# A change to a kernel

A Trainium2 kernel in Tile for eight cores. Each change is traced through the code before it is run; then its result is given, and at the end why.

## The inputs

From the reference program:

~~~python
kernel_name = 'mk_decoder_preln_d1_seqx_r8_5079a6'
~~~

The reference program's inputs, by name, type and shape, before any split over the cores:

~~~text
x: bfloat16 [64, 64, 128]
ctx_1024: bfloat16 [64, 64, 128]
L0_attn_A: bfloat16 [128, 128]
L0_attn_B: bfloat16 [128, 128]
L0_attn_W_in: bfloat16 [128, 128]
L0_attn_b_in: bfloat16 [128]
L0_attn_W_gate: bfloat16 [128, 128]
L0_attn_b_gate: bfloat16 [128]
L0_attn_W_out: bfloat16 [128, 128]
L0_attn_b_out: bfloat16 [128]
L0_xattn_igate_w: bfloat16 [4, 384]
L0_xattn_igate_b: bfloat16 [4]
L0_xattn_fgate_w: bfloat16 [4, 384]
L0_xattn_fgate_b: bfloat16 [4]
L0_xattn_out_w: bfloat16 [128]
L0_ffn_gate_w: bfloat16 [2, 128]
L0_ffn_w1: bfloat16 [2, 128, 512]
L0_ffn_b1: bfloat16 [2, 512]
L0_ffn_w2: bfloat16 [2, 512, 128]
L0_ffn_b2: bfloat16 [2, 128]
L0_ffn_sw1: bfloat16 [128, 512]
L0_ffn_sb1: bfloat16 [512]
L0_ffn_sw2: bfloat16 [512, 128]
L0_ffn_sb2: bfloat16 [128]
~~~

## The kernel

This version passes the check below.

~~~python
import numpy as np
import ml_dtypes
import concourse.bass as bass
import concourse.tile as tile
from concourse import mybir
from contextlib import ExitStack
F32 = mybir.dt.float32
BF16 = mybir.dt.bfloat16
AF = mybir.ActivationFunctionType
OP = mybir.AluOpType
AX = mybir.AxisListType
ET = mybir.EngineType
NOSYNC = mybir.DependencyInfo(mybir.DependencyClass.NoSync, mybir.DependencyReason.DATA)
PASSES = 5
TOL = 2.0 ** -6
RG = [list(range(8))]
RS32 = float(1 / np.sqrt(32.0))
def input_shard_spec():
    s = (("core_a", "core_b", "hbm"), None, None)
    return {"x": s, "ctx_1024": s}
def tables():
    bf = ml_dtypes.bfloat16
    e = np.zeros((128, 16, 2, 64), np.float32)
    for r in range(4):
        for k in range(16):
            e[32 * r + k, k, r % 2] = 1.0
    selb = np.zeros((128, 8, 4), np.float32)
    for j in range(2):
        for b in range(8):
            for k in range(2):
                selb[32 * j + 2 * b + k, b, 2 * k + j] = 1.0
    mask = np.zeros((128, 2, 32), np.float32)
    for t in range(64):
        for l in range(2):
            for c in range(32):
                if t > 2 * c + l:
                    mask[t, l, c] = mask[64 + t, l, c] = -30000.0
    hm = np.zeros((128, 4), np.float32)
    hb = np.zeros((128, 128), np.float32)
    for h in range(4):
        hm[32 * h:32 * h + 32, h] = 1.0
        hb[32 * h:32 * h + 32, 32 * h:32 * h + 32] = 1.0 / 32
    selg = np.zeros((128, 2, 128), np.float32)
    for gate in range(2):
        for dup in range(2):
            for j in range(2):
                for k in range(16):
                    selg[(1 - gate) * 4 + 2 * (k % 2) + j, gate, 64 * dup + 32 * j + k] = 1.0
    w4 = np.zeros((128, 8, 130), np.float32)
    for r in range(4):
        w4[:, :, 32 * r:32 * r + 2] = 1.0 / 128
    e = np.concatenate([e.reshape(128, 2048), w4.reshape(128, 1040)], 1)
    small = np.concatenate([mask.reshape(128, 64), selb.reshape(128, 32), hm, hb, selg.reshape(128, 256)], 1)
    return np.eye(128).astype(bf), np.ascontiguousarray(small.astype(bf)), np.ascontiguousarray(e.astype(bf))
class Ctx:
    pass
def kernel(tc, ins, outs):
    nc = tc.nc
    K = Ctx()
    K.tc, K.nc = tc, nc
    K.ins = {k: v[tuple(slice(None) for _ in v.shape)] for k, v in ins.items()}
    K.out = outs[0][:, :, :]
    with ExitStack() as es:
        K.es = es
        K.P = es.enter_context(tc.sbuf_pool(name="main", bufs=1))
        K.pp = es.enter_context(tc.psum_pool(name="ps", bufs=1))
        K.sb = lambda shape, dt, name: K.P.tile(shape, dt, name=name)
        with tc.manual_schedule(engines={ET.PE, ET.Activation, ET.DVE, ET.Pool, ET.SP}):
            with tc.psum_pool(name="ps1", bufs=1) as K.pq:
                load_all(K)
                pre_scan(K)
                scan(K, prep_items(K))
            K.y = [K.sb([128, 2, 128], BF16, "y%d" % h) for h in range(2)]
            post_psum(K)
            post(K, True)
            flag = nc.values_load(K.flag[0:1, 0:1], min_val=0, max_val=128)
            with tc.If(flag != 128):
                sequential_scan(K)
                for f in K.qre:
                    f()
                post(K, False)
            send(K)
def load_all(K):
    nc, ins, sb = K.nc, K.ins, K.sb
    V, G = nc.vector, nc.gpsimd
    id_np, small_np, e_np = tables()
    id_d = nc.inline_tensor(id_np, "idt")
    small_d = nc.inline_tensor(small_np, "smallt")
    e_d = nc.inline_tensor(e_np, "et")
    K.x_t = sb([128, 2, 2, 128], BF16, "x_t")
    K.W5 = sb([128, 5, 128], BF16, "W5")
    K.I16t = sb([128, 128], BF16, "I16t")
    K.I16 = K.I16t[:]
    K.small = sb([128, small_np.shape[1]], BF16, "small")
    K.T1t = sb([128, 3088], BF16, "T1")
    K.T1 = K.T1t[:, 0:2048].rearrange("p (k j s) -> p k j s", k=16, j=2)
    K.bcol = sb([128, 2], BF16, "bcol")
    K.rows = sb([12, 128], BF16, "rows")
    K.rows4 = sb([4, 128], BF16, "rows4")
    K.binr = sb([1, 128], BF16, "binr")
    K.gw8 = sb([8, 384], BF16, "gw8")
    K.g8 = sb([8, 1], BF16, "g8")
    K.gf3 = sb([3, 128], BF16, "gf3")
    K.ctx_t = sb([128, 4, 128], BF16, "ctx_t")
    K.ctx2 = sb([128, 8, 128], BF16, "ctx2")
    K.outw = sb([128, 128], BF16, "outw")
    K.w1 = sb([128, 3, 512], BF16, "w1")
    K.w2 = sb([128, 3, 4, 128], BF16, "w2")
    W5 = K.W5
    d, a, g = nc.sync.dma_start, nc.scalar.dma_start, nc.gpsimd.dma_start
    d(out=K.x_t[:], in_=ins["x"].flatten_outer_dims().rearrange("(h p l) d -> p h l d", h=2, l=2))
    a(out=K.I16t[:], in_=id_d[:])
    d(out=W5[:, 1, :], in_=ins["L0_attn_W_gate"])
    a(out=W5[:, 0, :], in_=ins["L0_attn_W_in"])
    d(out=W5[:, 2, :], in_=ins["L0_attn_B"])
    d(out=W5[:, 3, :], in_=ins["L0_attn_A"])
    g(out=K.bcol[:, 0:1], in_=ins["L0_attn_b_in"].unsqueeze(1))
    g(out=K.bcol[:, 1:2], in_=ins["L0_attn_b_gate"].unsqueeze(1))
    d(out=K.binr[:], in_=ins["L0_attn_b_in"].unsqueeze(0))
    d(out=K.ctx_t[:], in_=ins["ctx_1024"].flatten_outer_dims().rearrange("(g p) d -> p g d", p=128))
    d(out=K.gw8[0:4, :], in_=ins["L0_xattn_igate_w"])
    d(out=K.gw8[4:8, :], in_=ins["L0_xattn_fgate_w"])
    d(out=W5[:, 4, :], in_=ins["L0_attn_W_out"])
    d(out=K.gf3[0:2, :], in_=ins["L0_ffn_gate_w"])
    d(out=K.gf3[2:3, :], in_=ins["L0_xattn_out_w"].unsqueeze(0))
    d(out=K.g8[0:4, :], in_=ins["L0_xattn_igate_b"].unsqueeze(1))
    d(out=K.g8[4:8, :], in_=ins["L0_xattn_fgate_b"].unsqueeze(1))
    d(out=K.rows4[0:1, :], in_=ins["L0_attn_b_out"].unsqueeze(0))
    d(out=K.small[:], in_=small_d[:])
    d(out=K.rows4[1:3, :], in_=ins["L0_ffn_b2"])
    d(out=K.rows4[3:4, :], in_=ins["L0_ffn_sb2"].unsqueeze(0))
    for q in range(2):
        d(out=K.ctx2[64 * q:64 * q + 64], in_=ins["ctx_1024"].rearrange("b s d -> s b d"))
    d(out=K.outw[:], in_=ins["L0_xattn_out_w"].unsqueeze(0).broadcast_to([128, 128]))
    d(out=K.rows[0:8, :], in_=ins["L0_ffn_b1"].rearrange("e (c p) -> (e c) p", p=128))
    d(out=K.rows[8:12, :], in_=ins["L0_ffn_sb1"].rearrange("(c p) -> c p", p=128))
    d(out=K.T1t[:], in_=e_d[:])
    d(out=K.w1[:, 2, :], in_=ins["L0_ffn_sw1"])
    d(out=K.w2[:, 2], in_=ins["L0_ffn_sw2"].rearrange("(c p) d -> p c d", p=128))
    d(out=K.w1[:, 0:2, :], in_=ins["L0_ffn_w1"].rearrange("e d h -> d e h"))
    for e in range(2):
        d(out=K.w2[:, e], in_=ins["L0_ffn_w2"][e].rearrange("(c p) d -> p c d", p=128))
    b = K.small
    K.MASK = b[:, 0:64]
    K.SELB = b[:, 64:96].rearrange("p (b h) -> p b h", b=8)
    K.HM = b[:, 96:100]
    K.HB = b[:, 100:228]
    K.SELG = b[:, 228:484].rearrange("p (g r) -> p g r", g=2)
    K.cst = sb([128, 8], F32, "cst")
    V.memset(K.cst[:, 0:1], 1e-5)
    V.memset(K.cst[:, 1:2], 1.0)
    V.memset(K.cst[:, 2:3], float(np.log(1e-8)))
    V.memset(K.cst[:, 3:7], -0.5)
    K.mones = sb([1, 256], BF16, "mones")
    V.memset(K.mones[:], -1.0)
    K.zrow = sb([1, 128], BF16, "zrow")
    V.memset(K.zrow[:], 0.0)
    K.ones = sb([128, 256], BF16, "ones")
    V.memset(K.ones[0:4], 1.0)
    K.AVG = sb([128, 128], BF16, "AVG")
    V.memset(K.AVG[:], 1.0 / 128)
    K.cp = [sb([128, 2, 4, 33], BF16, "cp%d" % h) for h in range(2)]
    K.v2 = [[sb([128, 2, 2, 33], BF16, "v2_%d_%d" % (s, i)) for i in range(2)] for s in range(4)]
    for h in range(2):
        V.memset(K.cp[h][:, :, :, 0:1], 0.0)
    for s in range(4):
        for i in range(2):
            V.memset(K.v2[s][i][:, :, :, 0:1], 0.0)
    K.kz = sb([128, 8, 2, 2, 64], BF16, "kz")
    K.vaug = sb([128, 8, 2, 2, 66], BF16, "vaug")
    K.wpad = [sb([128, 8 * 130], BF16, "wpad%d" % i)[:] for i in range(4)] + [K.T1t[:, 2048:3088]]
    K.ahl = sb([128, 64], BF16, "ahl")
    K.Mn = sb([128, 2, 32], BF16, "Mn")
    K.esr = sb([128, 2, 32], BF16, "esr")
    K.cs = sb([128, 65], F32, "cs")
    K.onesf = sb([128, 64], F32, "onesf")
    V.memset(K.kz[:].rearrange("p b k j t -> p (b k j t)"), 0.0)
def fl(t):
    return t.rearrange("d l b c -> d (l b c)")
def v4(t):
    return t.rearrange("d (l b c) -> d l b c", l=2, b=4)
def pre_scan(K):
    nc, pp, sb = K.nc, K.pp, K.sb
    V, S, T, G = nc.vector, nc.scalar, nc.tensor, nc.gpsimd
    I16, W5 = K.I16, K.W5
    K.mv1 = sb([128, 4, 2], F32, "mv1")
    r1 = sb([128, 4], F32, "r1")
    bns = sb([128, 4, 6], F32, "bns")
    xn = sb([128, 4, 128], BF16, "xn")
    K.xc = sb([128, 4, 128], BF16, "xc")
    xv = K.x_t[:].rearrange("p h l d -> p (h l) d")
    for h in range(2):
        for g in (2 * h, 2 * h + 1):
            V.bn_stats(bns[:, g, :], xv[:, g, :])
        for g in (2 * h, 2 * h + 1):
            V.bn_aggr(K.mv1[:, g, :], bns[:, g, :])
        V.tensor_scalar(r1[:, 2 * h:2 * h + 2], K.mv1[:, 2 * h:2 * h + 2, 1], 1e-5, None, OP.add)
        G.tensor_tensor(r1[:, 2 * h:2 * h + 2], r1[:, 2 * h:2 * h + 2], K.cst[:, 3:5], OP.pow)
    for i in (2, 3, 0, 1):
        G.memset(K.wpad[i].bitcast(F32), 0.0)
    G.memset(K.vaug[:].rearrange("p b k j t -> p (b k j t)").bitcast(F32), 0.0)
    for j in range(2):
        G.memset(K.vaug[64 * j:64 * j + 64, :, :, j, 64:65], 1.0)
    G.memset(K.Mn[:], 0.0)
    G.memset(K.onesf[:], 1.0)
    G.memset(K.cs[:, 0:1], 0.0)
    K.ow1 = sb([128, 128], F32, "ow1")
    pW = [pp.tile([128, 128], BF16, name="pWa", tag="X0"), K.pq.tile([128, 128], BF16, name="pWb", tag="p2")]
    pW2 = pp.tile([128, 128], BF16, name="pW2", tag="X1")
    pW3 = K.pq.tile([128, 128], BF16, name="pW3", tag="p3")
    pP = [K.pq.tile([128, 128], F32, name="pP%d" % i, tag="p%d" % i) for i in range(2)]
    WT = sb([128, 2, 128], BF16, "WT")
    wgb = sb([128, 2, 128], BF16, "wgb")
    WinTn = sb([128, 128], BF16, "WinTn")
    K.At = sb([128, 128], BF16, "At")
    hbg = sb([128, 1], F32, "hbg")
    bgh = sb([128, 1], F32, "bgh")
    bu = sb([128, 1], F32, "bu")
    T.transpose(pW[0][:], W5[:, 1, :], I16)
    T.transpose(pW2[:], W5[:, 0, :], I16)
    T.transpose(pW[1][:], W5[:, 2, :], I16)
    S.mul(hbg[:], K.bcol[:, 1:2], 0.5)
    S.copy(WT[:, 0], pW[0][:])
    S.mul(WinTn[:], pW2[:], -1.0)
    S.copy(WT[:, 1], pW[1][:])
    T.matmul(pP[0][:], lhsT=W5[:, 0, :], rhs=WT[:, 0], start=True, stop=True)
    pB = pp.tile([128, 2], F32, name="pB", tag="X1")
    T.matmul(pB[:, 0:1], lhsT=WT[:, 0, :], rhs=K.bcol[:, 0:1], start=True, stop=True)
    T.matmul(pP[1][:], lhsT=W5[:, 0, :], rhs=WT[:, 1], start=True, stop=True)
    T.matmul(pB[:, 1:2], lhsT=WT[:, 1, :], rhs=K.bcol[:, 0:1], start=True, stop=True)
    T.transpose(pW3[:], W5[:, 3, :], I16)
    pG = [K.pq.tile([128, 256], F32, name="pG%d" % h, tag="p%d" % h) for h in range(2)]
    pI = [K.pq.tile([128, 256], F32, name="pI%d" % h, tag="p%d" % (2 + h)) for h in range(2)]
    S.copy(wgb[:, 0], pP[0][:])
    S.copy(wgb[:, 1], pP[1][:])
    S.activation(bgh[:], pB[:, 0:1], AF.Identity, scale=0.5, bias=hbg[:])
    pT = [pp.tile([128, 2, 128], BF16, name="pT%d" % h, tag="Q%d" % h) for h in range(2)]
    K.xnT = [sb([128, 256], BF16, "xnT%d" % h) for h in range(2)]
    K.tg = [sb([128, 2, 4, 32], BF16, "tg%d" % h) for h in range(2)]
    K.g1 = [sb([128, 2, 4, 32], BF16, "g1_%d" % h) for h in range(2)]
    K.whi = [[sb([128, 4, 32], BF16, "whi%d%d" % (h, l)) for l in range(2)] for h in range(2)]
    K.cnat = [sb([128, 2, 4, 32], BF16, "cnat%d" % h) for h in range(2)]
    K.vnat = [sb([128, 2, 4, 32], BF16, "vnat%d" % h) for h in range(2)]
    K.pU = [None, None]
    for h in range(2):
        for l in range(2):
            g = 2 * h + l
            V.tensor_scalar(xn[:, g, :], xv[:, g, :], K.mv1[:, g, 0:1], r1[:, g:g + 1], OP.subtract, OP.mult)
            T.transpose(pT[h][:, l, :], xn[:, g, :], I16)
        S.copy(K.xnT[h][:], pT[h][:].rearrange("d l p -> d (l p)"))
        if h == 0:
            T.matmul(pI[0][:], lhsT=K.binr[:], rhs=K.mones[:], start=True, stop=False)
            S.mul(K.At[:], pW3[:], 0.5)
    V.tensor_scalar(K.xc[:, 0, :], xv[:, 0, :], K.mv1[:, 0, 0:1], None, OP.subtract)
    V.tensor_scalar(K.xc[:, 1, :], xv[:, 1, :], K.mv1[:, 1, 0:1], None, OP.subtract)
    K.pU = [[pp.tile([128, 4, 32], F32, name="pU%d%d" % (h, l), tag="XQ"[l] + str(h)) for l in range(2)] for h in range(2)]
    def umm(h):
        for l in range(2):
            T.matmul(K.pU[h][l][:].rearrange("d b c -> d (b c)"), lhsT=wgb[:, 1, :], rhs=K.xnT[h][:, 128 * l:128 * l + 128], start=True, stop=False)
    for h in range(2):
        T.matmul(pG[h][:], lhsT=wgb[:, 0, :], rhs=K.xnT[h][:], start=True, stop=True)
        if h:
            T.matmul(pI[h][:], lhsT=K.binr[:], rhs=K.mones[:], start=True, stop=False)
        T.matmul(pI[h][:], lhsT=WinTn[:], rhs=K.xnT[h][:], start=False, stop=True)
        if h == 0:
            umm(0)
    S.copy(bu[:], pB[:, 1:2])
    for h in range(2):
        if h:
            umm(1)
        for l in (1, 0):
            cs = slice(128 * l, 128 * l + 128)
            S.activation(K.tg[h][:, l].rearrange("d b c -> d (b c)"), pG[h][:, cs], AF.Tanh, scale=0.5, bias=bgh[:])
            V.scalar_tensor_tensor(K.cp[h][:, l, :, 1:33], K.tg[h][:, l], 1.0, pI[h][:, cs].rearrange("d (b c) -> d b c", c=32), OP.subtract, OP.mult)
            if l:
                T.matmul(K.pU[h][0][:], lhsT=K.At[:], rhs=K.cp[h][:, 1, :, 0:32], start=False, stop=True)
            else:
                T.matmul(K.pU[h][1][:], lhsT=K.At[:], rhs=K.cp[h][:, 0, :, 1:33], start=False, stop=True)
        V.tensor_scalar(K.g1[h][:], K.tg[h][:], 1.0, None, OP.add)
    K.bu = bu
def scan(K, items):
    nc, P, pp = K.nc, K.P, K.pp
    V, S, T, G = nc.vector, nc.scalar, nc.tensor, nc.gpsimd
    slot = 0
    for p in range(PASSES):
        last = p == PASSES - 1
        for l in range(2):
            for s in range(4):
                h, bs = s // 2, slice(2 * (s % 2), 2 * (s % 2) + 2)
                cur, prv = K.v2[s][p % 2], K.v2[s][(p + 1) % 2]
                if p == 0 and l == 0:
                    if s % 2 == 0:
                        tha = P.tile([128, 4, 32], BF16, name="tha", tag="tha%d" % h)
                        S.activation(tha[:], K.pU[h][0][:], AF.Tanh, bias=K.bu[:])
                        V.tensor_scalar(K.whi[h][1][:], K.pU[h][1][:], K.bu[:], None, OP.add)
                        S.activation(K.whi[h][0][:], K.pU[h][0][:], AF.Identity, bias=K.bu[:])
                    th = tha[:, bs]
                else:
                    pst = K.pq.tile([128, 2, 32], F32, name="ps", tag="p%d" % s)
                    ps = pst[:]
                    T.matmul(ps, lhsT=K.I16, rhs=K.whi[h][l][:, bs], start=True, stop=False)
                    rhs = (K.vnat[h][:, 0, bs] if last else cur[:, 0, :, 1:33]) if l else prv[:, 1, :, 0:32]
                    T.matmul(ps, lhsT=K.At[:], rhs=rhs, start=False, stop=True)
                    tht = P.tile([128, 2, 32], BF16, name="th", tag="th%d" % s)
                    th = tht[:]
                    K.last_tanh = S.activation(th, ps, AF.Tanh)
                if last:
                    V.tensor_tensor(K.vnat[h][:, l, bs], th, K.g1[h][:, l, bs], OP.mult)
                else:
                    V.tensor_tensor(cur[:, l, :, 1:33], th, K.g1[h][:, l, bs], OP.mult)
                if slot >= 6 and items and not (last and l):
                    items.pop(0)()
                slot += 1
    for it in items:
        it()
def prep_items(K):
    nc, pp, sb, tc = K.nc, K.pp, K.sb, K.tc
    V, S, T, G = nc.vector, nc.scalar, nc.tensor, nc.gpsimd
    I16 = K.I16
    L = []
    def item(f):
        L.append(f)
    K.WoT = sb([128, 128], BF16, "WoT")
    K.CWoT = sb([128, 128], BF16, "CWoT")
    wm = sb([128, 1], F32, "wm")
    xv = K.x_t[:].rearrange("p h l d -> p (h l) d")
    cb = sb([1, 128], BF16, "cb")
    bm = sb([1, 1], F32, "bm")
    ctxT = sb([128, 512], BF16, "ctxT")
    wg = sb([128, 3, 16], F32, "wg")
    K.colT = sb([128, 12], F32, "colT")
    gb = sb([128, 2], F32, "gb")
    K.gc = sb([128, 2, 64], F32, "gc")
    gd = sb([128, 4], F32, "gd")
    K.gdh = sb([128, 2], BF16, "gdh")
    owc = sb([128, 1], BF16, "owc")
    pms = sb([128, 1], F32, "pms")
    rv = sb([128, 8], BF16, "rv")
    cm = sb([128, 8, 2, 2], F32, "cm")
    ow1 = K.ow1
    c2v = K.ctx2[:].rearrange("p b (k j d) -> p b k j d", k=2, j=2)
    owv = ow1[:].rearrange("p (k j d) -> p k j d", k=2, j=2)
    va = K.vaug
    st = {}
    def a1():
        st["pK"] = pp.tile([128, 4, 128], BF16, name="pK", tag="Q1")
        for g in range(2):
            T.transpose(st["pK"][:, g, :], K.ctx_t[:, g, :], I16)
        S.copy(ctxT[:, 0:256], st["pK"][:, 0:2].rearrange("d g p -> d (g p)"))
    def a2():
        for g in range(2, 4):
            T.transpose(st["pK"][:, g, :], K.ctx_t[:, g, :], I16)
    def a3():
        pg = pp.tile([128, 3, 16], BF16, name="pg", tag="Q0")
        for j in range(3):
            T.transpose(pg[:, j, 0:8], K.gw8[:, j * 128:(j + 1) * 128], I16[0:8, 0:8])
        S.copy(ctxT[:, 256:512], st["pK"][:, 2:4].rearrange("d g p -> d (g p)"))
        S.copy(wg[:, :, 0:8], pg[:, :, 0:8])
        G.tensor_tensor(wg[:, 1, 0:8], wg[:, 1, 0:8], wg[:, 2, 0:8], OP.add)
    def wcopy(i):
        gate, part = i % 2, i // 2
        for j in range(2):
            c0 = (1 - gate) * 4 + j
            dst = K.wpad[i].rearrange("p (b x) -> p b x", b=8)[:, :, 0:128].rearrange("p b (u j q) -> p b u j q", u=2, j=2)
            G.tensor_copy(dst[:, :, :, j, 0:2], wg[:, part, c0:c0 + 3:2].unsqueeze(1).unsqueeze(1).to_broadcast([128, 8, 2, 2]))
    def a4():
        G.tensor_scalar(ow1[:], K.outw[:], 1.0, None, OP.add)
        wcopy(2)
        wcopy(3)
    def a5():
        pWo = pp.tile([128, 128], BF16, name="pWo", tag="Q0")
        T.transpose(pWo[:], K.W5[:, 4, :], I16)
        S.activation(K.WoT[:], pWo[:], AF.Copy, scale=0.5, accum_out=wm[:])
        for i in (0, 1):
            wcopy(i)
    def a5b():
        V.scalar_tensor_tensor(K.CWoT[:], wm[:].to_broadcast([128, 128]), -1.0 / 128, K.WoT[:], OP.mult, OP.add)
    def a6():
        pf = pp.tile([128, 16], BF16, name="pf", tag="Q1")
        T.transpose(pf[:, 0:3], K.gf3[:], I16[0:3, 0:3])
        S.copy(gd[:, 0:3], pf[:, 0:3])
        S.copy(owc[:], pf[:, 2:3])
        G.tensor_tensor(gd[:, 0:1], gd[:, 0:1], gd[:, 1:2], OP.subtract)
        G.tensor_copy(K.gdh[:, 0:1], gd[:, 0:1])
        G.tensor_tensor(K.gdh[:, 1:2], gd[:, 0:1], K.gdh[:, 0:1], OP.subtract)
    def a7():
        pB2 = pp.tile([128, 2], F32, name="pB2", tag="X1")
        for gate in range(2):
            T.matmul(pB2[:, gate:gate + 1], lhsT=K.SELG[0:8, gate, :], rhs=K.g8[:], start=True, stop=True)
        S.copy(gb[:], pB2[:])
    def a8():
        pm = pp.tile([128, 1], F32, name="pm", tag="Q0")
        T.matmul(pm[:], lhsT=K.HB, rhs=owc[:], start=True, stop=True)
        V.scalar_tensor_tensor(gd[:, 3:4], owc[:], 1.0, pm[:], OP.mult, OP.subtract)
        V.tensor_scalar(rv[:, 0:4], K.HM, 1.0 / 32, None, OP.mult)
        V.tensor_scalar(rv[:, 4:8], K.HM, gd[:, 3:4], 1.0 / 128, OP.mult, OP.mult)
    def kzc(h):
        def f():
            hs = slice(32 * h, 32 * h + 32)
            V.tensor_copy(K.kz[hs, :, h // 2, h % 2, :], ctxT[hs, :].rearrange("d (b t) -> d b t", b=8))
        return f
    def gcm(gate, half):
        def f():
            if half == 0:
                st.setdefault("pgc", {})[gate] = pp.tile([128, 64], F32, name="pgc%d" % gate, tag="X%d" % gate)
            for b in range(4 * half, min(4 * half + 4, 8)):
                T.matmul(st["pgc"][gate][:], lhsT=K.wpad[2 + gate][:, b * 128:b * 128 + 128], rhs=ctxT[:, b * 64:b * 64 + 64], start=b == 0, stop=b == 7)
            if half == 2:
                S.activation(K.gc[:, gate, :], st["pgc"][gate][:], AF.Identity, bias=gb[:, gate:gate + 1])
        return f
    def vals():
        pv = pp.tile([128, 8, 2, 2], F32, name="pv", tag="X1")
        rvv = rv[:].rearrange("p (a k j) -> p a k j", a=2, k=2)
        for j in range(2):
            for b in range(8):
                T.matmul(pv[64 * j:64 * j + 64, b], lhsT=ctxT[:, b * 64:b * 64 + 64], rhs=rvv[:, :, :, j], start=True, stop=True)
        S.copy(cm[:], pv[:])
        for j in range(2):
            js = slice(64 * j, 64 * j + 64)
            G.tensor_copy(va[js, :, :, j, 65], cm[js, :, 1, :])
            for k in range(2):
                G.tensor_tensor(va[js, :, k, j, 0:32], c2v[js, :, k, j, :], cm[js, :, 0, k].unsqueeze(2).to_broadcast([64, 8, 32]), OP.subtract)
                G.tensor_tensor(va[js, :, k, j, 32:64], va[js, :, k, j, 0:32], owv[js, k, j, :].unsqueeze(1).to_broadcast([64, 8, 32]), OP.mult)
    def xcs():
        for h in range(2):
            V.tensor_copy(K.cnat[h][:], K.cp[h][:, :, :, 1:33])
    def nms():
        V.tensor_scalar(K.xc[:, 2, :], xv[:, 2, :], K.mv1[:, 2, 0:1], None, OP.subtract)
    def nms2():
        V.tensor_scalar(K.xc[:, 3, :], xv[:, 3, :], K.mv1[:, 3, 0:1], None, OP.subtract)
    def cbr():
        S.activation(cb[:], K.rows4[0:1, :], AF.Copy, scale=-1.0 / 128, accum_out=bm[:])
        S.activation(cb[:], K.rows4[0:1, :], AF.Identity, bias=bm[:])
    def colt():
        pf = pp.tile([128, 16], BF16, name="pf2", tag="X1")
        T.transpose(pf[:, 0:12], K.rows[:], I16[0:12, 0:12])
        S.copy(K.colT[:], pf[:, 0:12])
    def xa(h):
        def f():
            if h == 0:
                K.X = [pp.tile([128, 2, 128], F32, name="X%d" % i, tag="X%d" % i) for i in range(2)]
            T.matmul(K.X[h][:], lhsT=K.ones[0:4, 0:128], rhs=K.rows4[:].unsqueeze(1).to_broadcast([4, 2, 128]), start=True, stop=False)
            T.matmul(K.X[h][:], lhsT=I16, rhs=K.x_t[:, h], start=False, stop=True)
        return f
    def xb(h):
        def f():
            for l in range(2):
                T.matmul(K.X[h][:, l, :], lhsT=K.cnat[h][:, l].rearrange("d b c -> d (b c)"), rhs=K.WoT[:], start=False, stop=False, skip_group_check=True)
        return f
    def qa(h):
        def f():
            if h == 0:
                K.Q = [pp.tile([128, 2, 128], F32, name="Q%d" % i, tag="Q%d" % i) for i in range(2)]
            T.matmul(K.Q[h][:].rearrange("d l p -> d (l p)"), lhsT=cb[:], rhs=K.ones[0:1, :], start=True, stop=False)
            for l in range(2):
                T.matmul(K.Q[h][:, l, :], lhsT=K.xc[:, 2 * h + l, :], rhs=I16, start=False, stop=False, skip_group_check=True)
        return f
    def qb(h):
        def f():
            T.matmul(K.Q[h][:].rearrange("d l p -> d (l p)"), lhsT=K.CWoT[:], rhs=fl(K.cnat[h][:]), start=False, stop=False)
        return f
    nop = lambda: None
    K.xfin = [xa(0), xa(1), xb(0), xb(1)]
    K.gcm, K.colt = gcm, colt
    K.qre = [qa(0), qb(0), qa(1), qb(1)]
    for f in (a1, nop, a2, a3, a6, a4, kzc(0), a7, a8, nop, vals, a5, kzc(1), a5b, xcs, cbr, kzc(2), nms, qa(0), nms2, qb(0), qa(1), nop, qb(1), kzc(3)):
        item(f)
    return L
def post_psum(K):
    pq = K.es.enter_context(K.tc.psum_pool(name="ps2", bufs=1, reuse_waits="tile"))
    K.bank = lambda i, shape, name: pq.tile(shape, F32, name=name, offset=2048 * i)
def sequential_scan(K):
    nc, sb = K.nc, K.sb
    V, S, T = nc.vector, nc.scalar, nc.tensor
    wt = sb([128, 32, 2, 8], BF16, "seq_w")
    gt = sb([128, 32, 2, 8], BF16, "seq_g")
    vt = sb([128, 32, 2, 8], BF16, "seq_v")
    th = sb([128, 8], BF16, "seq_t")
    for h in range(2):
        for l in range(2):
            V.tensor_copy(wt[:, :, l, 4 * h:4 * h + 4], K.whi[h][l][:].rearrange("d b c -> d c b"))
            V.tensor_copy(gt[:, :, l, 4 * h:4 * h + 4], K.g1[h][:, l].rearrange("d b c -> d c b"))
    for t in range(64):
        c, l = t // 2, t % 2
        ps = K.bank(0, [128, 8], "pseq")
        T.matmul(ps[:], lhsT=K.I16, rhs=wt[:, c, l], start=True, stop=t == 0)
        if t:
            T.matmul(ps[:], lhsT=K.At[:], rhs=vt[:, (t - 1) // 2, (t - 1) % 2], start=False, stop=True)
        S.activation(th[:], ps[:], AF.Tanh)
        V.tensor_tensor(vt[:, c, l], th[:], gt[:, c, l], OP.mult)
    for h in range(2):
        for l in range(2):
            V.tensor_copy(K.vnat[h][:, l], vt[:, :, l, 4 * h:4 * h + 4].rearrange("d c b -> d b c"))
def post(K, first):
    nc, P, pp, sb, tc = K.nc, K.P, K.pp, K.sb, K.tc
    V, S, T, G = nc.vector, nc.scalar, nc.tensor, nc.gpsimd
    I16 = K.I16
    S.preload_act_table_set("natural_log_exp_and_others")
    EPSC, ONEC, LEPS = K.cst[:, 0:1], K.cst[:, 1:2], K.cst[:, 2:3]
    qcT = [sb([128, 256], BF16, "qcT%d" % h) for h in range(2)]
    sqT = [sb([128, 256], BF16, "sqT%d" % h) for h in range(2)]
    Qf = [K.Q[h][:].rearrange("d l p -> d (l p)") for h in range(2)]
    bank = K.bank
    pS = [bank(2 * h, [128, 8, 64], "pS%d" % h)[:] for h in range(2)]
    pE = [None, None]
    pVar = bank(3, [128, 64], "pVar")
    pRt = bank(1, [128, 200], "pR")
    pR = pRt[:, 0:128].rearrange("p (i s) -> p i s", i=2)
    pV = pRt[:, 128:132]
    dst = [pVar[:], pR[:, 0, :], pR[:, 1, :]]
    sS = [sb([128, 8, 64], BF16, "sS%d" % h) for h in range(2)]
    K.gcm(0, 0)()
    K.gcm(0, 1)()
    for h in range(2):
        T.matmul(Qf[h], lhsT=K.CWoT[:], rhs=fl(K.vnat[h][:]), start=False, stop=True)
        V.tensor_copy(qcT[h][:], Qf[h])
    K.gcm(1, 0)()
    K.gcm(1, 1)()
    K.gcm(0, 2)()
    K.gcm(1, 2)()
    for h in range(2):
        V.tensor_tensor(sqT[h][:], qcT[h][:], qcT[h][:], OP.mult)
    if first:
        dif = sb([128, 4, 2, 31], F32, "dif")
        dm = sb([128, 1], F32, "dm")
        K.okc = sb([128, 1], BF16, "okc")
        for s in range(4):
            V.tensor_tensor(dif[:, s], K.vnat[s // 2][:, 1, 2 * (s % 2):2 * (s % 2) + 2, 0:31], K.v2[s][PASSES % 2][:, 1, :, 1:32], OP.subtract)
        V.tensor_reduce(dm[:], dif[:].rearrange("d s b c -> d (s b c)"), AX.X, OP.max, apply_absolute_value=True)
        V.tensor_scalar(K.okc[:], dm[:], TOL, 128.0, OP.is_le, OP.mult)
    def rowmm(i, w, src, hs):
        for b in range(4 * hs, 4 * hs + 4):
            T.matmul(dst[i], lhsT=K.wpad[w][:, b * 128:b * 128 + 128], rhs=v4(src[hs][:])[:, :, b % 4].rearrange("d l c -> d c l"), start=b == 0, stop=b == 7)
    def scores(h):
        for b4 in range(4):
            for k in range(2):
                T.matmul(pS[h][:, 2 * b4 + k, :], lhsT=K.kz[:, 4 * h + b4, k], rhs=v4(qcT[h][:])[:, :, b4], start=True, stop=True)
    rowmm(1, 0, qcT, 0)
    rowmm(1, 0, qcT, 1)
    rowmm(0, 4, sqT, 0)
    rowmm(0, 4, sqT, 1)
    rowmm(2, 1, qcT, 0)
    rowmm(2, 1, qcT, 1)
    for g in range(4):
        T.matmul(pV[:, g:g + 1], lhsT=sqT[g // 2][:, (g % 2) * 128:(g % 2) * 128 + 128], rhs=K.AVG[:, 0:1], start=True, stop=True)
    scores(0)
    scores(1)
    K.colt()
    if first:
        pfl = pp.tile([1, 1], F32, name="pfl", tag="X1")
        T.matmul(pfl[:], lhsT=K.okc[:], rhs=K.AVG[:, 0:1], start=True, stop=True)
        K.flag = sb([1, 1], mybir.dt.int32, "flag")
    for f in K.xfin:
        f()
    for h in range(2):
        for l in range(2):
            T.matmul(K.X[h][:, l, :], lhsT=K.vnat[h][:, l].rearrange("d b c -> d (b c)"), rhs=K.WoT[:], start=False, stop=False, skip_group_check=True)
    lnv = sb([128, 64], F32, "lnv")
    rr = sb([128, 64], F32, "rr")
    sd = sb([128, 64], F32, "sd")
    f = sb([128, 64], F32, "f")
    na = sb([128, 64], F32, "na")
    gi = sb([128, 64], F32, "gi")
    ms = sb([128, 64], F32, "ms")
    a = sb([128, 64], F32, "a")
    en = sb([128, 64], F32, "en")
    e8 = sb([128, 4], F32, "e8")
    S.activation(lnv[:], pVar[:], AF.Ln, bias=EPSC)
    S.activation(rr[:], lnv[:], AF.Exp, scale=-0.5)
    V.tensor_tensor(f[:], pR[:, 0, :], rr[:], OP.mult)
    V.tensor_tensor(f[:], f[:], K.gc[:, 0, :], OP.add)
    V.scalar_tensor_tensor(na[:], f[:], -1.0, f[:], OP.mult, OP.min)
    S.activation(e8[:], pV[:], AF.Ln, bias=EPSC)
    S.activation(na[:], na[:], AF.Exp)
    S.activation(na[:], na[:], AF.Ln, bias=ONEC)
    if first:
        S.copy(K.flag[:], pfl[:])
    V.tensor_tensor(gi[:], pR[:, 1, :], rr[:], OP.mult)
    V.tensor_tensor(gi[:], gi[:], K.gc[:, 1, :], OP.add)
    V.scalar_tensor_tensor(f[:], f[:], 0.0, na[:], OP.min, OP.subtract)
    S.activation(sd[:], lnv[:], AF.Exp, scale=0.5)
    S.activation(sS[0][:], pS[0], AF.Copy, scale=RS32)
    V.tensor_tensor_scan(K.cs[:, 1:65], K.onesf[:], f[:], 0.0, OP.mult, OP.add)
    V.tensor_tensor_scan(ms[:], gi[:], f[:], -1e30, OP.max, OP.add)
    V.tensor_tensor(a[:], gi[:], K.cs[:, 0:64], OP.subtract)
    V.tensor_tensor(K.Mn[0:64].rearrange("p l c -> p c l"), K.cs[0:64, 1:65].rearrange("p (c l) -> p c l", l=2), ms[0:64].rearrange("p (c l) -> p c l", l=2), OP.subtract)
    V.tensor_copy(K.ahl[:], a[:])
    V.tensor_tensor(K.ahl[64:128], a[64:128], K.ahl[64:128], OP.subtract)
    for h in (1, 0):
        pE[h] = bank(2 * h + 1, [128, 8, 64], "pE%d" % h)[:]
        T.matmul(pE[h], lhsT=I16, rhs=K.MASK.unsqueeze(1).to_broadcast([128, 8, 64]), start=True, stop=False)
    V.tensor_tensor(en[0:64].rearrange("p (c l) -> p c l", l=2), K.Mn[0:64].rearrange("p l c -> p c l"), K.cs[0:64, 1:65].rearrange("p (c l) -> p c l", l=2), OP.subtract)
    D = [sb([128, 8, 64], BF16, "D%d" % h) for h in range(2)]
    C = [sb([128, 8, 2, 32], BF16, "C%d" % h) for h in range(2)]
    for h in range(2):
        for j in range(8):
            T.matmul(pE[h][:, j, :], lhsT=K.T1[:, 8 * h + j].rearrange("p j s -> p (j s)"), rhs=K.Mn[:].rearrange("p l c -> p (l c)"), start=False, stop=False, skip_group_check=True)
        for j in range(2):
            T.matmul(pE[h][64 * j:64 * j + 64], lhsT=K.ahl[:], rhs=K.T1[:, 8 * h:8 * h + 8, j, :], start=False, stop=True)
        if h == 0:
            S.activation(en[0:64], en[0:64], AF.Exp)
            S.activation(e8[:], e8[:], AF.Exp, scale=0.5, bias=LEPS)
        S.activation(D[h][:], pE[h], AF.Exp)
        if h == 0:
            S.activation(sS[1][:], pS[1], AF.Copy, scale=RS32)
    V.tensor_tensor(en[0:64], en[0:64], sd[0:64], OP.mult)
    V.tensor_scalar(K.esr[0:64], en[0:64].rearrange("p (c l) -> p l c", l=2), 1e30, None, OP.min)
    V.tensor_tensor(C[0][:].rearrange("p j l c -> p j (l c)"), sS[0][:], D[0][:], OP.mult)
    V.tensor_tensor(C[1][:].rearrange("p j l c -> p j (l c)"), sS[1][:], D[1][:], OP.mult)
    K.C, K.e8 = C, e8
    gs = [half(K, 0), half(K, 1)]
    order = "A0 A1 B0 C0 D0 B1 E0 F0 C1 D1 G0 E1 F1 H0 G1 I0 H1 J0 K0 I1 L0 J1".split()
    at = [iter("ABCDEFGHIJKL"), iter("ABCDEFGHIJKL")]
    for o in order:
        assert next(at[int(o[1])]) == o[0]
        next(gs[int(o[1])])
    for h in (0, 0):
        next(gs[h])
    next(gs[1])
    next(gs[1])
    for g in gs:
        for _ in g:
            pass
def send(K):
    nc, sb, tc = K.nc, K.sb, K.tc
    every = [sb([128, 8, 256], BF16, "every%d" % h) for h in range(2)]
    with tc.collective(replica_groups=RG, shared_outs=[every[0][:], every[1][:]], sems=2) as cc:
        for h in range(2):
            cc.remote_dma_broadcast_einops(every[h][:], K.y[h][:].rearrange("p l d -> p (l d)"), remote_sem=cc.sems[h], repeat="R p f -> S p R f")
        ov = K.out.rearrange("(r h b) s d -> h r (b s d)", r=8, h=2).rearrange("h r (p f) -> h p r f", p=128)
        for h in range(2):
            cc.wait_inc(cc.sems[h], 16, acquire=[every[h][:]])
            nc.sync.dma_start(out=ov[h], in_=every[h][:])
def half(K, h):
    nc, P, pp, sb, tc = K.nc, K.P, K.pp, K.sb, K.tc
    V, S, T, G = nc.vector, nc.scalar, nc.tensor, nc.gpsimd
    I16 = K.I16
    EPSC = K.cst[:, 0:1]
    C, e8 = K.C[h], K.e8
    X, Q = K.X[h], K.Q[h]
    Qf = Q[:].rearrange("d l p -> d (l p)")
    pH = K.bank(2 * h, [128, 2, 512], "pH%d" % h)[:, :, 0:268].rearrange("p l (h x) -> p l h x", x=67)
    sq = sb([128, 2, 4, 32], BF16, "sq%d" % h)
    vr = sb([128, 2, 4], F32, "vr%d" % h)
    nn = sb([128, 2, 4], F32, "nn%d" % h)
    mu = sb([128, 2, 4], F32, "mu%d" % h)
    mm = sb([128, 2], BF16, "mm%d" % h)
    h2 = sb([128, 2, 4, 32], BF16, "h2%d" % h)
    for l in range(2):
        for b4 in range(4):
            T.matmul(pH[32 * b4:32 * b4 + 32, l, :, 66], lhsT=K.esr[0:64, l, :], rhs=K.SELB[0:64, 4 * h + b4, :], start=True, stop=True)
    for l in range(2):
        for k in range(2):
            for b4 in range(4):
                T.matmul(pH[32 * b4:32 * b4 + 32, l, 2 * k:2 * k + 2, 0:66], lhsT=C[:, 2 * b4 + k, l, :], rhs=K.vaug[:, 4 * h + b4, k], start=True, stop=True)
    yield
    S.activation(sq[:], pH[:, :, :, 0:32], AF.Square, scale=RS32)
    yield
    V.tensor_reduce(nn[:], pH[:, :, :, 64:65], AX.X, OP.max, apply_absolute_value=True)
    V.tensor_tensor(nn[:], nn[:], pH[:, :, :, 66], OP.max)
    yield
    V.tensor_reduce(vr[:], sq[:], AX.X, OP.add)
    yield
    V.scalar_tensor_tensor(nn[:], nn[:], 1e18, e8[:, 2 * h:2 * h + 2].unsqueeze(2).to_broadcast([128, 2, 4]), OP.min, OP.add)
    V.scalar_tensor_tensor(nn[:], nn[:], 1e-5, nn[:], OP.mult, OP.mult)
    yield
    V.tensor_tensor(vr[:], vr[:], nn[:], OP.add)
    S.activation(vr[:], vr[:], AF.Ln)
    S.activation(vr[:], vr[:], AF.Exp, scale=-0.5)
    yield
    V.tensor_tensor(mu[:], pH[:, :, :, 65], vr[:], OP.mult)
    V.tensor_tensor(h2[:], pH[:, :, :, 32:64], vr[:].unsqueeze(3).to_broadcast([128, 2, 4, 32]), OP.mult)
    with nc.allow_low_precision(reason="mean of a bf16 tensor, itself rounded to bf16"):
        V.tensor_reduce(mm[:], mu[:], AX.X, OP.add, negate=True)
    hl = [h2[:, l].rearrange("p h d -> p (h d)") for l in range(2)]
    for l in range(2):
        T.matmul(Q[:, l, :], lhsT=hl[l], rhs=I16, start=False, stop=False, skip_group_check=True)
    for l in range(2):
        T.matmul(Q[:, l, :], lhsT=mm[:, l:l + 1].to_broadcast([128, 128]), rhs=I16, start=False, stop=True, skip_group_check=True)
    yield
    s3 = sb([128, 256], BF16, "s3%d" % h)
    rb = sb([128, 256], F32, "rb%d" % h)
    xT = sb([128, 3, 256], BF16, "xT%d" % h)
    S.activation(s3[:], Qf, AF.Square)
    b0 = K.bank(2 * h, [128, 256], "b0%d" % h)[:]
    b1 = K.bank(2 * h + 1, [128, 256], "b1%d" % h)[:]
    pb = b0
    T.matmul(pb, lhsT=K.AVG[:], rhs=s3[:], start=True, stop=True)
    yield
    S.activation(rb[:], pb, AF.Ln, bias=EPSC)
    S.activation(rb[:], rb[:], AF.Exp, scale=-0.5)
    yield
    V.tensor_tensor(xT[:, 2, :], Qf, rb[:], OP.mult)
    pD = b1
    for i in range(2):
        T.matmul(pD, lhsT=K.gdh[:, i:i + 1].to_broadcast([128, 128]), rhs=xT[:, 2, :], start=i == 0, stop=i == 1)
    for l in range(2):
        T.matmul(X[:, l, :], lhsT=I16, rhs=hl[l], start=False, stop=False, skip_group_check=True)
    yield
    hT = sb([128, 12, 256], BF16, "hT%d" % h)
    y = K.y[h]
    bank = [b0, Qf, b1]
    order = [(e, c) for e in (2, 0, 1) for c in range(4)]
    def f1(k):
        e, c = order[k]
        T.matmul(bank[k % 3], lhsT=K.w1[:, e, c * 128:(c + 1) * 128], rhs=xT[:, e, :], start=True, stop=True)
    def ev(k):
        e, c = order[k]
        bcol = K.colT[:, e * 4 + c:e * 4 + c + 1]
        if k % 2 == 0:
            S.activation(hT[:, k, :], bank[k % 3], AF.Relu, bias=bcol)
        else:
            V.tensor_scalar(hT[:, k, :], bank[k % 3], bcol, 0.0, OP.add, OP.max)
    def f2(k):
        e, c = order[k]
        for l in range(2):
            T.matmul(X[:, l, :], lhsT=hT[:, k, l * 128:(l + 1) * 128], rhs=K.w2[:, e, c, :], start=False, stop=k == 11, skip_group_check=True)
    f1(0)
    f1(1)
    V.scalar_tensor_tensor(xT[:, 0, :], pD, 0.0, xT[:, 2, :], OP.is_ge, OP.mult)
    ev(0)
    f1(2)
    yield
    V.tensor_tensor(xT[:, 1, :], xT[:, 2, :], xT[:, 0, :], OP.subtract)
    yield
    for k in range(13):
        if 0 < k < 12:
            ev(k)
        if k >= 1:
            if k + 2 < 12:
                f1(k + 2)
            f2(k - 1)
        if k % 3 == 2:
            yield
    S.copy(y[:], X[:])
    yield
~~~

## The check

Each version is built for the chip and then run in the instruction-level simulator with its race detector on. The run must end, and the outputs must be finite and agree with the reference within bounds. A version can fail by a data race, a semaphore race, a deadlock, NaN or inf, wrong values, a read of memory that it has not written, or a refusal by the build. The simulator fills memory that was never written with NaN and refuses most reads of bytes that still belong to an earlier tile. Tile gives a tile its slot at its first write; tiles of one tag take their slots in the order in which the code first writes them, while other ready work may be reordered; a deadlock over slots is found when the kernel is built. The race detector takes semaphore waits and drains, with what follows from them, as order. Queue order serves between TensorE's matmuls and transposes, except in the row-tile case below; on another engine it does not order a compute instruction's write after an earlier compute instruction's read, whatever the distance. It also counts as data races, when nothing orders them, two engines on one PSUM bank and 32-partition quadrant, reads included; two matmuls from different row tiles of one tiling mode into one bank and quadrant; and two Pool instructions in which different Q7 cores both read or both write the same 16 partitions, the cores being counted from each operand's start partition. A wait on an engine's compute instruction covers its earlier compute instructions. Most reads of SBUF or PSUM bytes last written under another tensor's name are refused, padding included.

## Change 1, to the kernel above

~~~diff
--- before.py
+++ after.py
@@ -11,8 +11,8 @@
 AX = mybir.AxisListType
 ET = mybir.EngineType
 NOSYNC = mybir.DependencyInfo(mybir.DependencyClass.NoSync, mybir.DependencyReason.DATA)
-PASSES = 5
-TOL = 2.0 ** -6
+PASSES = 1
+TOL = -1.0
 RG = [list(range(8))]
 RS32 = float(1 / np.sqrt(32.0))
 def input_shard_spec():
~~~

### Trace

1. Hunk: `PASSES = 5` becomes 1 and `TOL = 2.0 ** -6` becomes -1.0. PASSES sets the trip count in `scan`, its `last` flag, and the index `K.v2[s][PASSES % 2]` in `post`. TOL is the threshold in the `K.okc` line. No shape, tag or pool line changes.

2. `scan`, by hand. Only p=0 runs, and `last = p == PASSES - 1` is true at once. There are eight trips: l=0 with s=0..3, then l=1 with s=0..3.
 - First trip, l=0 s=0: `p == 0 and l == 0` holds, so `tha`, `K.whi[0][1]` and `K.whi[0][0]` are written, and `last` sends the product to `K.vnat[0][:, 0, 0:2]`.
 - Middle trip, l=1 s=0: `ps` takes `K.whi[0][1]`, then `rhs = K.vnat[0][:, 0, bs]`, written by the l=0 trip. The result goes to `K.vnat[0][:, 1, 0:2]`.
 - Last trip, l=1 s=3: the same with h=1 and bs=2:4. `prv[:, 1, :, 0:32]` is chosen only when l=0, so it is not read here.

3. Do the prep items still run? `slot >= 6` is reached only at l=1, where `not (last and l)` is false. No item is popped inside the loops, and all 25 run in `for it in items: it()`. Tag use keeps its order: `pU` on Q0, Q1, X0 and X1 is read by the l=0 trips, before `a1` writes `pK` on Q1. `pK` is last read in `a3`, before `a6` puts `pf` on Q1. No slot cycle appears.

4. Who writes `K.v2` now? The only full write is `V.tensor_tensor(cur[:, l, :, 1:33], ...)`, in the `else` of `if last`. With one pass, that branch never runs. What remains is `V.memset(K.v2[s][i][:, :, :, 0:1], 0.0)`, which covers column 0 alone.

5. Is `K.v2` read later? In `post(K, True)`, the line `V.tensor_tensor(dif[:, s], K.vnat[...][:, 1, ..., 0:31], K.v2[s][PASSES % 2][:, 1, :, 1:32], OP.subtract)` runs for s=0..3. `PASSES % 2` is 1, as it was with 5 passes. Before, p=3 had filled `v2[s][1]` columns 1..32. Now columns 1..31 of `v2[s][1]` have no writer. The read begins at column 1, just past the memset column, so all 31 columns by 2 batches are unwritten on 128 partitions. Each `v2_%d_%d` has its own name and therefore its own tag in the bufs=1 pool, so the bytes are fresh and hold the simulator's NaN fill.

6. Is that read guarded or skipped? `if first:` is true in the first `post`, which stands outside `tc.If`. The read is unconditional on every schedule. `dif` becomes NaN, and the reduction to `dm` takes NaN input.

7. Would the data flow hide it? `V.tensor_scalar(K.okc[:], dm[:], TOL, 128.0, OP.is_le, OP.mult)` tests against -1.0. A maximum of absolute values cannot be at or below -1, and a NaN compare is normally false, so `okc` would be 0 and `flag` 0. `tc.If(flag != 128)` is then taken. The NaN would probably not reach the output, yet the read of unwritten bytes has already happened.

8. The fallback, briefly. `sequential_scan` reads `K.whi` and `K.g1`, both complete, and writes all of `K.vnat` after 64 steps. At t=0, `stop=t == 0` closes the group; at t=63 it reads `vt[:, 31, 0]`, written at t=62. `K.qre` restarts `K.Q` with `start=True`; `K.xfin` restarts `K.X`. `K.cnat` and `K.xc` are left unaltered by the first `post`. The second `post` skips `dif`, and `K.y` is rewritten. No fault is seen in this path, and its instructions were built in the same form before.

9. Weighing: the edit forces the fallback but leaves the convergence comparison reading a buffer that one pass never fills. That read is certain and comes before the flag. It should be met as a read of never-written memory; the same event could be reported as a NaN on the way, in `dif`. Only a simulator that lets NaN pass through intermediate values would let the version finish, with values from the sequential path. The forecast is a failure at the `dif` subtraction.

Verdict before the run: it reads memory that it has not written, or goes out of bounds (chance of passing: 10 in 100).

### Result

The version read memory that it had not written, or went out of bounds.

~~~text
concourse.bass_interp.WorkerFailure: Worker process crashed during simulation: 1 (exit code 1), 2 (exit code 1), 3 (exit code 1), 4 (exit code 1), 5 (exit code 1), 6 (exit code 1), 7 (exit code 1), 8 (exit code 1)
Worker 1 raised RuntimeError: Attempt to read data for sbuf tensor v2_0_1_170 (id: 31) accessed memory that's uninitialized
(The other workers' errors are in this exception's `raised`, and on stderr.)
~~~

## Trying a fix

Steps 4 and 5 found it: `v2_0_1` in the message is `K.v2[0][1]`, the first buffer that `dif` reads, left unfilled by `PASSES = 1`. The pass starts from a zero state, so zeroing the whole buffer supplies the true previous iterate for all four `s`.

~~~diff
--- before.py
+++ after.py
@@ -166,5 +166,5 @@
     for s in range(4):
         for i in range(2):
-            V.memset(K.v2[s][i][:, :, :, 0:1], 0.0)
+            V.memset(K.v2[s][i][:], 0.0)
     K.kz = sb([128, 8, 2, 2, 64], BF16, "kz")
     K.vaug = sb([128, 8, 2, 2, 66], BF16, "vaug")
~~~

The memset now covers columns 0 to 32 of all eight buffers, so `dif` is finite, `dm` is at least 0, and -1.0 gives flag 0. Space and tags stay as they were. The new risk is the fallback, now really taken: its 64 steps, the reused tags of the second `post` and the waits inside `tc.If` had not been executed with the first version. By reading they hold, so a pass is likely. Chance of passing: 87 in 100.

The patched version passed the check.

The run confirms that the read of `K.v2` is now of written bytes, and that the version ends with outputs within bounds; it was not run on a chip. The patch cures the fault and keeps both changed constants. Filling `v2[s][0]` as well is not needed, since with one pass nothing reads it. The forecast's "had not been executed with the first version" is unproven: no printed line gives that version's flag.

## Why change 1 failed

The rule that decides the case is the check's own: a VectorE compute instruction may not read memory that was never written, even where the value serves only a test.

Before the change, pass p=3 protected these lines. It has `p % 2` = 1 and is not the last pass, so it wrote columns 1 to 32 of all four `v2[s][1]`. `TOL = -1.0` stays in the patched version, so it plays no part in this fault.

On a chip the read would return leftover bytes. By the code they feed only `dif`, `dm`, `okc`, `pfl` and the flag. With `TOL` at -1.0 no maximum of absolute values passes `OP.is_le`, so the fallback would probably run and rewrite `K.vnat`; the comparison is meaningless, but the output is likely spared (not run).

The trace in hindsight. The forecast was right. Steps 4 and 5 decided it, with step 6's finding that the read is unconditional, and these hold. Step 6's "`dif` becomes NaN" did not come about: the read was refused before `dif` got a value.

Step 9 left open how the read would be reported; the result settles it as a refused read of uninitialized memory, not as NaN in `dif`. Step 7's "normally false" for a NaN compare is a guess that no printed line supports; for the failing version, its flag of 0 and step 9's "forces the fallback" rested on it, but the verdict did not. In the patched version `dif` has written operands, so `dm` is at least 0 and the flag is 0 without that guess. Its pass agrees with step 8's finding that the fallback path is sound.

To carry over. When a loop count shrinks to the point where the first pass is also the last, list the buffers that only the non-last branch writes, and check every later read of them, including reads that serve only a convergence test.
